# A change to a kernel

A Trainium2 kernel in raw Bass. Each change is traced through the code before it is run; then its result is given, and at the end why.

## The inputs

From the reference program:

~~~python
kernel_name = 'mk_flamingo_gated_d2_seqx_r4_9dbcd0'
~~~

The reference program's inputs, by name, type and shape:

~~~text
x: float32 [8, 512, 256]
ctx_1024: float32 [8, 512, 256]
g_xattn: float32 [2]
g_ffn: float32 [2]
L0_xattn_gamma_media: float32 [256]
L0_xattn_beta_media: float32 [256]
L0_xattn_gamma_lat: float32 [256]
L0_xattn_beta_lat: float32 [256]
L0_xattn_Wq: float32 [256, 1024]
L0_xattn_bq: float32 [1024]
L0_xattn_Wkv: float32 [256, 2048]
L0_xattn_bkv: float32 [2048]
L0_xattn_Wo: float32 [1024, 256]
L0_xattn_bo: float32 [256]
L0_ffn_Wg: float32 [256, 16]
L0_ffn_w1: float32 [16, 256, 1024]
L0_ffn_w2: float32 [16, 1024, 256]
L1_xattn_w_q: float32 [256, 256]
L1_xattn_w_k: float32 [256, 256]
L1_xattn_w_v: float32 [256, 256]
L1_xattn_w_o: float32 [256, 256]
L1_ffn_gate_w: float32 [8, 256]
L1_ffn_gate_bias: float32 [8]
L1_ffn_w1: float32 [8, 512, 256]
L1_ffn_w2: float32 [8, 256, 512]
L1_ffn_w3: float32 [8, 512, 256]
L1_ffn_sw1: float32 [512, 256]
L1_ffn_sw2: float32 [256, 512]
L1_ffn_sw3: float32 [512, 256]
~~~

## The kernel

This version passes the check below. Parts that the changes do not touch are left out, as marked.

~~~python
from contextlib import ExitStack
import numpy as np
import concourse.bass as bass
from concourse import mybir
ALU = mybir.AluOpType
ACT = mybir.ActivationFunctionType
AX = mybir.AxisListType
F32 = mybir.dt.float32
F32R = mybir.dt.float32r
I32 = mybir.dt.int32
P = 128
B, S, D = 8, 512, 256
TB = S // P
NT = B * TB
DC = D // P
# ... lines 16 to 19 left out
KV0 = 2 * S
KT0 = KV0 // P
# ... lines 22 to 35 left out
def layer0_attention(nc, t_in, K, tg, route, x1_dram, tables, qk_dram, blocks_dram):
    ident = K.ident
    with ExitStack() as ctx:
        def sb(name, shape, dt=F32):
            return ctx.enter_context(nc.sbuf_tensor("a_" + name, shape, dt))
        def sem(name):
            return ctx.enter_context(nc.semaphore("a_" + name))
        w_stage = sb("w_stage", [P, 2, 2, DC, DH0])
        wqk = [sb("wqk_hi", [P, 2, 2, DC, DH0], F32R), sb("wqk_lo", [P, 2, 2, DC, DH0], F32R)]
        wv = [sb("wv_hi", [P, DC, INNER], F32R), sb("wv_lo", [P, DC, INNER], F32R)]
        wo = [sb("wo_hi", [P, H0, D], F32R), sb("wo_lo", [P, H0, D], F32R)]
        affine = sb("affine", [P, 4, D])
        bias = sb("bias", [P, H0, 3])
        tbo = sb("tbo", [P, D])
        x_in = sb("x_in", [P, 2 * TB, D])
        y = sb("y", [P, 2 * TB, D])
        stats = sb("stats", [P, 2 * TB, 6])
        mv = sb("mv", [P, 2 * TB, 2])
        var = sb("var", [P, 2 * TB])
        rstd = sb("rstd", [P, 2 * TB])
        vtmp = sb("vtmp", [P, TB])
        consts = sb("consts", [P, 4])
        x_acc = route.x_acc
        kvT = [sb("kvT_hi", [P, DC, KV0], F32R), sb("kvT_lo", [P, DC, KV0], F32R)]
        zero = sb("zero", [P, 1024])
        blank = sb("blank", [P, RT, WIDE])
        zT = zero[:].rearrange("p (c n) -> p c n", c=DC)
        qT = [sb("qT_hi", [P, 2, S], F32R), sb("qT_lo", [P, 2, S], F32R)]
        kT = [sb("kT_hi", [P, 2, KV0], F32R), sb("kT_lo", [P, 2, KV0], F32R)]
        v = [sb("v_hi", [P, KT0, 2 * DH0], F32R), sb("v_lo", [P, KT0, 2 * DH0], F32R)]
        neg_max = sb("neg_max", [P, TB])
        row_sum = sb("row_sum", [P, 2, TB])
# ... lines 68 to 74 stand in the diff
        ps_s = ctx.enter_context(nc.psum_tensor("a_scores", [P, 2, KV0], F32))
        loaded = sem("loaded")
        lat_affine, media_affine, bias_load, wv_load, wo_load = (
            sem(name) for name in ("lat_affine", "media_affine", "bias_load", "wv_load", "wo_load"))
        cleared = sem("cleared")
        w_load = [sem("w_load_A"), sem("w_load_B")]
        w_split = sem("w_split")
        big_hi = sem("big_hi")
        wv_lo_done, wo_lo_done = sem("wv_lo_done"), sem("wo_lo_done")
        pool_step = sem("pool_step")
        set_up = sem("set_up")
        x_load = sem("x_load")
        stats_ready = sem("stats_ready")
        rstd_ready = sem("rstd_ready")
        y_ready = sem("y_ready")
        pj_full = sem("pj_full")
        pj_out = sem("pj_out")
        hi_done = sem("hi_done")
        s_full = sem("s_full")
        max_done = sem("max_done")
        exp_done = sem("exp_done")
# ... lines 96 to 102 stand in the diff
        aggr_done = sem("aggr_done")
        acc_init = sem("acc_init")
        stored = sem("stored")
        (x_d, ctx_d, g_x, g_f, gm, bm, gl, bl, wq_d, bq_d, wkv_d, bkv_d, wo_d, bo_d) = t_in
        xv = x_d.rearrange("b (t p) d -> p b t d", p=P)
        cv = ctx_d.rearrange("b (t p) d -> p b t d", p=P)
        x1v = x1_dram.rearrange("b (t p) d -> p b t d", p=P)
        wq_v = wq_d.rearrange("(c p) (h d) -> p h c d", p=P, d=DH0)
        wk_v = wkv_d[:, 0:INNER].rearrange("(c p) (h d) -> p h c d", p=P, d=DH0)
        wv_v = wkv_d[:, INNER:].rearrange("(c p) n -> p c n", p=P)
# ... lines 113 to 118 stand in the diff
        def by_query(side, qt):
            return side[:, :, qt * P:(qt + 1) * P].rearrange("p k (a j) -> p k a j", a=4)
        def from_blocks(view):
            return view.rearrange("p (a k j) -> p k a j", a=4, k=KT0)
        def at(v4, i):
            return v4[:, bass.ds(i, 1)].rearrange("p o t d -> p (o t) d")
        FIRST = (("pro", 2), ("pro", 3), ("qk", 0), ("pro", 0), ("pro", 1), ("qk", 1), ("qk", 2))
# ... lines 126 to 142 stand in the diff
            if n == 0:
                steps = [step for step in steps if step[0] not in ("fin", "out") and step not in (("left", 3), ("right", 3))]
                steps.insert(steps.index(("qk", 2)) + 1, ("tb", 0))
            return steps
        def is_use(step):
            return step[0] in TURNS + ("qk", "v", "out", "pro", "zt", "lg", "cn", "tb") or step == ("fin", 1)
        def highs(step):
            return step[0] in TURNS + ("qk", "v", "pro") or step == ("fin", 1)
        START, HIGH_START, FIN_DONE, OUT_DONE, KEYS_DONE, TURNED, LAID = [7], [7], {}, {}, {0: 7}, {}, {}
        ROUTED = {}
        for n in range(B * H0):
            uses = [step for step in plan(n // 8, n % 8 // 2, n % 2) if is_use(step)]
            if ("qk", 2) in uses:
                KEYS_DONE[n + 1] = START[n] + max(uses.index(("qk", 1)), uses.index(("qk", 2))) + 1
            for j in range(1, 4, 2):
                if ("pro", j) in uses:
                    LAID[n, j // 2] = START[n] + uses.index(("pro", j)) + 1
            for qt in range(2, TB):
                if ("right", qt) in uses:
                    TURNED[n - (qt == 3), qt] = START[n] + uses.index(("right", qt)) + 1
            for use in (("zt", 1), ("lg", 0), ("cn", 0)):
                if use in uses:
                    ROUTED[use, n // 8 - 1] = START[n] + uses.index(use) + 1
# ... lines 166 to 181 left out
        def _(sp):
            dma = nc.sync.dma_start
            def load_x(b):
                dma(x_in[:, TB:, :], at(xv, b)).then_inc(x_load, 16)
            def load_ctx(b):
                dma(x_in[:, 0:TB, :], at(cv, b)).then_inc(x_load if b else media_affine, 16)
            def load_w(n, h, par):
                dma(w_stage[:, par, 0], at(wq_v, h)).then_inc(w_load[par], 16)
                dma(w_stage[:, par, 1], at(wk_v, h)).then_inc(w_load[par], 16)
            def load_row(i, row, sem_of):
                dma(affine[:, i], row.rearrange("(o d) -> o d", o=1).to_broadcast([P, D])).then_inc(sem_of, 16)
# ... lines 193 to 199 left out
            with nc.allow_non_contiguous_dma(reason="columns of biases, once"):
                dma(bias[:, :, 0], bq_d.rearrange("(h p) -> p h", p=P)).then_inc(bias_load, 16)
                dma(bias[:, :, 1], bkv_d[0:INNER].rearrange("(h p) -> p h", p=P)).then_inc(bias_load, 16)
                dma(bias[:, :, 2], bkv_d[INNER:].rearrange("(h p) -> p h", p=P)).then_inc(loaded, 16)
            load_w(1, 1, 1)
            dma(tbo[:], bo_d.rearrange("(o d) -> o d", o=1).to_broadcast([P, D])).then_inc(loaded, 16)
            dma(route.wg[:], route.wg_d.rearrange("(c p) e -> p c e", p=P)).then_inc(loaded, 16)
            sp.wait_ge(w_split, 1)
            load_w(2, 2, 0)
            sp.wait_ge(w_split, 2)
            load_w(3, 3, 1)
            zero_d = tables[0].rearrange("(p k r) d -> p k (r d)", p=P, r=1024 // D)
            blank_d = tables[1].rearrange("(j p t) d -> p j (t d)", p=P, t=RT)
            def clear(n):
                if n == 0:
                    sp.wait_ge(set_up, 1)
                    sp.wait_ge(K.filled, 11)
                some = zero_d[:, n * ZEROS // 8:(n + 1) * ZEROS // 8]
                if some.shape[1]:
                    dma(some, zero[:].rearrange("p (o n) -> p o n", o=1).to_broadcast([P, some.shape[1], 1024])).then_inc(cleared, 16)
                some = blank_d[:, n * NR // 8:(n + 1) * NR // 8]
                dma(some, blank[:].rearrange("p (o t) d -> p o (t d)", o=1).to_broadcast([P, some.shape[1], RT * WIDE])).then_inc(cleared, 16)
                par, c, empty = n // 4, n // 2 % 2, (32, 96)[n % 2]
                q_none = qk_dram[par, 0, c, empty:empty + 16].rearrange("r (j k) n -> r j (k n)", k=2)
# ... lines 224 to 243 stand in the diff
                    if b:
                        sp.wait_ge(pj_out, OUT_DONE[8 * b - 1])
                        dma(at(x1v, b - 1), x_acc[:, (b - 1) % 2]).then_inc(stored, 16)
                    if b < B - 1:
                        sp.wait_ge(acc_init, b + 1)
                        load_x(b + 1)
                        load_ctx(b + 1)
            for b in range(B):
                for hp in range(4):
                    step(b, hp, 0)
                    step(b, hp, 1)
            sp.wait_ge(stored, 16 * (B - 1))
            sp.wait_ge(cleared, N_CLEARED)
        @block.gpsimd
        def _(pool):
            g = nc.gpsimd
            K.fill(nc, pool)
            for i, value in enumerate((-0.5, EPS, DH0 ** -0.5, 0.0)):
                g.memset(consts[:, i:i + 1], value).then_inc(pool_step, 1)
            g.memset(flat(blank[:]), 0.0).then_inc(K.filled, 1)
            pool.wait_ge(K.filled, 10)
            g.iota(blank[:, :, D:D + 1].rearrange("p t o -> p (t o)").bitcast(I32), pattern=[[P, RT]], base=B * S,
# ... lines 266 to 298 left out
            def spread_ctx():
                pool.wait_ge(stats_ready, 2)
                g.tensor_tensor(rstd[:, 0:TB], var[:, 0:TB], const(0, [P, TB]), ALU.pow).then_inc(rstd_ready, 1)
            def normalise(b, half):
                tiles = slice(half * TB, half * TB + TB)
                every = [P, TB, D]
                gamma = affine[:, 2 * half:2 * half + 1].to_broadcast(every)
                beta = affine[:, 2 * half + 1:2 * half + 2].to_broadcast(every)
                std = rstd[:, tiles].rearrange("p (t o) -> p t o", o=1).to_broadcast(every)
                done = 8 + 6 * (b - 1) + (0 if half else 3)
                pool.wait_ge(rstd_ready, b + 2)
                g.tensor_tensor(y[:, tiles], x_in[:, tiles], mv[:, tiles, 0:1].to_broadcast(every), ALU.subtract).then_inc(scaled, 1)
                pool.wait_ge(scaled, done + 1)
                g.tensor_tensor(y[:, tiles], y[:, tiles], gamma, ALU.mult).then_inc(scaled, 1)
                pool.wait_ge(scaled, done + 2)
                g.tensor_tensor(y[:, tiles], y[:, tiles], std, ALU.mult).then_inc(scaled, 1)
                pool.wait_ge(scaled, done + 3)
                g.tensor_tensor(y[:, tiles], y[:, tiles], beta, ALU.add).then_inc(y_ready, 4)
            pool.wait_ge(pool_step, 4)
            inverse_std(0)
            split_w(0, 0, 32)
            spread_ctx()
            split_w(1, 1, 32)
# ... lines 322 to 328 stand in the diff
                if n + 2 < 8 * B:
                    split_w(n + 2, par, 32 * (4 * b + hp) + 64)
                if (hp, par) == (0, 1) and b:
                    route_inverse_std(route, pool, b - 1)
                if (hp, par) == (1, 1) and b < B - 1:
# ... lines 334 to 339 stand in the diff
                        pool.wait_ge(media_affine, 48)
                    normalise(b + 1, 2 - hp)
                if (hp, par) == (3, 1) and b:
                    if b == 1:
                        pool.wait_ge(cleared, N_CLEARED)
                    route_scatter(route, pool, b - 1)
            def pair(b, hp):
                step(b, hp, 0)
                step(b, hp, 1)
            batches(pool, pair)
        @block.scalar
        def _(act):
            a = nc.scalar.activation
            dma = nc.scalar.dma_start
            dma(tg[:, 0:2], g_x.rearrange("(o d) -> o d", o=1).to_broadcast([P, 2])).then_inc(wv_load, 16)
            dma(tg[:, 2:4], g_f.rearrange("(o d) -> o d", o=1).to_broadcast([P, 2])).then_inc(wv_load, 16)
            act.wait_ge(wv_load, 32)
            a(tg[:], tg[:], ACT.Tanh).then_inc(big_hi, 1)
            act.wait_ge(x_load, 16)
            act.wait_ge(media_affine, 48)
            act.wait_ge(lat_affine, 32)
            dma(wv_in.rearrange("p (c n) -> p c n", c=DC), wv_v).then_inc(wv_load, 16)
            def use_bank(use, u, bank, n, par, b):
                kind, j = use
                src = pj[:, bank, :]
                if not highs(use):
                    return
                if use == ("qk", 0) and n < 0:
                    act.wait_ge(set_up, 2)
                act.wait_ge(pj_full, u + 1)
                if kind == "qk":
                    i = min(j, 1)
                    a(qk_dst(0, j, 1 - par), src, ACT.Identity, bias=bias[:, (n + 1) % H0, i:i + 1]).then_inc(hi_done, 1)
                elif kind == "v":
                    a(flat(v[0][:, 2 * j:2 * j + 2, :]), src, ACT.Copy).then_inc(hi_done, 1)
                elif kind in TURNS:
                    half = TURNS.index(kind)
                    a(pT[0][:, 4 * half:4 * half + 4, j * P:(j + 1) * P], src.rearrange("p (k q) -> p k q", k=4), ACT.Copy).then_inc(hi_done, 1)
                elif kind == "pro":
                    c, half = j % 2, j // 2
                    a(kvT[0][:, c, half * S:(half + 1) * S], src, ACT.Copy).then_inc(hi_done, 1)
                else:
                    a(oT[0][:], src, ACT.Copy).then_inc(hi_done, 1)
            def staged_high(n, t):
                act.wait_ge(turned_back[t], 64 * n + 64)
# ... lines 385 to 394 stand in the diff
                use_bank(use, u, u % RING, -1, 1, 0)
                if use == ("pro", 1):
                    dma(wo_in.rearrange("p (h n) -> p h n", n=D), wo_v).then_inc(wo_load, 16)
                    act.wait_ge(wv_load, 48)
                    a(flat(wv[0][:]), wv_in, ACT.Copy).then_inc(big_hi, 1)
            def step(b, hp, par):
                n = 8 * b + 2 * hp + par
                u = START[n]
                late = None
                steps = [at for at in plan(b, hp, par) if at[0] != "tr"]
                for (kind, j), following in zip(steps, steps[1:] + [None]):
                    if kind == "scores" and following[0] not in ("fin", "scores"):
                        late = j
                        continue
                    if kind == "scores":
                        exp(n, j, par)
                    elif kind == "hi":
                        staged_high(n, j)
                    elif is_use((kind, j)):
                        use_bank((kind, j), u, u % RING, n, par, b + 1)
                        u += 1
                    if late is not None and kind != "left":
                        exp(n, late, par)
                        late = None
                    if n == 1 and (kind, j) == ("scores", 1):
# ... lines 420 to 426 stand in the diff
                step(b, hp, 1)
            batches(act, pair)
            for i, use in enumerate((("left", 3), ("right", 3), ("fin", 1))):
                use_bank(use, START[8 * B] + i, (START[8 * B] + i) % RING, 8 * B, 0, 0)
        @block.vector
        def _(dve):
            ve = nc.vector
            def lo(out, ps, hi_ap, bias_ap=None):
                if bias_ap is None:
                    return ve.tensor_tensor(out, ps, hi_ap.bitcast(F32), ALU.subtract)
                return ve.scalar_tensor_tensor(out, ps, bias_ap, hi_ap.bitcast(F32), ALU.add, ALU.subtract)
            def use_bank(use, u, k, bank, n, par, b):
                kind, j = use
                src = pj[:, bank, :]
                if highs(use):
                    dve.wait_ge(hi_done, k + 1)
                else:
                    dve.wait_ge(pj_full, u + 1)
                if kind == "qk":
                    i = min(j, 1)
                    lo(qk_dst(1, j, 1 - par), src, qk_dst(0, j, 1 - par), bias[:, (n + 1) % H0, i:i + 1]).then_inc(pj_out, 1)
                elif kind == "v":
                    lo(flat(v[1][:, 2 * j:2 * j + 2, :]), src, flat(v[0][:, 2 * j:2 * j + 2, :])).then_inc(pj_out, 1)
# ... lines 450 to 459 left out
                        dve.wait_ge(pj_out, u)
                        dve.wait_ge(acc_init, (n - 1) // 8 + 1)
                        dve.wait_ge(inv_done, n)
                    for t in range(2):
                        tile = x_acc[:, (n - 1) // 8 % 2, 2 * j + t]
                        last = ve.scalar_tensor_tensor(tile, src[:, t * D:(t + 1) * D], inv_sum[:, 1 - par, 2 * j + t:2 * j + t + 1], tile, ALU.mult, ALU.add)
                    last.then_inc(pj_out, 1)
                elif kind == "tb":
                    dve.wait_ge(loaded, 16 * N_CONST)
                    ve.tensor_tensor(tbo[:], tbo[:], src[:, 0:D], ALU.add).then_inc(pj_out, 1)
                    dve.wait_ge(pj_out, u + 1)
                    dve.wait_ge(big_hi, 1)
                    ve.tensor_scalar(tbo[:], tbo[:], tg[:, 0:1], None, ALU.mult).then_inc(set_up, 1)
                elif kind == "zt":
                    if n // 8 == 1 and j == 0:
                        dve.wait_ge(cleared, N_CLEARED)
                    ve.tensor_copy(zT[:, j], src).then_inc(pj_out, 1)
                elif kind == "lg":
                    ve.tensor_copy(flat(route.logits[:]), src[:, 0:TB * E0]).then_inc(pj_out, 1)
                elif kind == "cn":
                    ve.tensor_copy(flat(route.counts[:]), src[:, 0:2 * TB * E0]).then_inc(pj_out, 1)
                else:
                    lo(oT[1][:], src, oT[0][:]).then_inc(pj_out, 1)
# ... lines 483 to 491 stand in the diff
            def row_max(n, qt):
                dve.wait_ge(s_full, 4 * n + qt + 1)
                ve.tensor_reduce(neg_max[:, qt:qt + 1], ps_s[:, qt % 2, :], AX.X, ALU.max, negate=True).then_inc(max_done, 1)
            def invert_sums(n, par):
                dve.wait_ge(exp_done, 4 * n + 4)
                ve.reciprocal(inv_sum[:, par, :], row_sum[:, par, :]).then_inc(inv_done, 1)
            def first_statistics(half):
                done, tiles = 4 * (1 - half), slice(half * TB, half * TB + TB)
                for t in range(half * TB, half * TB + TB):
                    ve.bn_stats(stats[:, t, :], x_in[:, t, :]).then_inc(bn_done, 1)
                for i in range(TB):
                    dve.wait_ge(bn_done, done + i + 1)
                    ve.bn_aggr(mv[:, half * TB + i, :], stats[:, half * TB + i, :]).then_inc(aggr_done, 1)
                dve.wait_ge(aggr_done, done + TB)
                spread = flat(mv[:, tiles, 1:2])
                ve.tensor_scalar(var[:, tiles], spread, EPS, None, ALU.add).then_inc(stats_ready, 1)
            def statistics(b, part):
                T = 2 * TB
                if part == 0:
                    dve.wait_ge(x_load, 32 * b + 16)
                for t in ((0, 1, 2), (3, 4, 5), (6, 7))[part]:
                    if t:
# ... lines 514 to 562 left out
            def step(b, hp, par):
# ... lines 564 to 569 left out
                for kind, j in plan(b, hp, par):
# ... lines 571 to 602 left out
                    elif after == ("scores", 2):
                        if at == (0, 1) and not b:
                            dve.wait_ge(big_hi, 3)
                            ve.scalar_tensor_tensor(flat(wo[1][:]), wo_in, tg[:, 0:1], flat(wo[0][:]).bitcast(F32), ALU.mult, ALU.subtract).then_inc(wo_lo_done, 1)
# ... lines 607 to 610 left out
                        elif at == (2, 0) and b:
                            route_number(route, dve, b - 1)
                            route_choose(route, dve, b - 1)
                        elif at == (3, 0) and b:
                            route_number_rows(route, dve, b - 1)
                    elif after == ("scores", 3):
                        if at == (3, 1) and b:
                            route_locate(route, dve, b - 1)
                            route_keep(route, dve, b - 1)
            def pair(b, hp):
                step(b, hp, 0)
                step(b, hp, 1)
            batches(dve, pair)
            n, u = 8 * B, START[8 * B]
            invert_sums(n - 1, 1)
            for i, use in enumerate((("left", 3), ("right", 3), ("fin", 1), ("out", 0), ("out", 1))):
                use_bank(use, u + i, HIGH_START[n] + i, (u + i) % RING, n, 0, 0)
        @block.tensor
        def _(pe):
            t = nc.tensor
            def free_bank(u):
                if u >= RING:
                    pe.wait_ge(pj_out, u - RING + 1)
# ... lines 634 to 640 stand in the diff
                return last
            def use_bank(use, u, bank, n, par, b, hp):
                kind, j = use
                dst = pj[:, bank, :]
                if kind == "qk" and (n, int(j != 1)) in LAID:
                    pe.wait_ge(pj_out, LAID[n, int(j != 1)])
                if kind == "qk" and j == 0:
                    pe.wait_ge(w_split, n + 2)
                elif kind == "v" and j == 0:
                    pe.wait_ge(wv_lo_done, 1)
                elif kind == "tb":
                    pe.wait_ge(loaded, 16 * N_CONST)
                    pe.wait_ge(wo_load, 16)
                elif kind == "out" and j == 0:
                    pe.wait_ge(wo_lo_done, 1)
                    pe.wait_ge(pj_out, FIN_DONE[n - 1])
                elif kind == "lg":
                    pe.wait_ge(pj_out, ROUTED[("zt", 1), n // 8 - 1])
                elif kind == "pro" and j in (2, 0):
                    pe.wait_ge(y_ready, 8 * b + (4 if j == 2 else 8))
                elif kind == "left":
                    pe.wait_ge(exp_done, 4 * (n - (j == 3)) + j + 1)
                if use != ("fin", 1):
                    free_bank(u)
                if kind == "qk":
                    span = (slice(S, KV0), slice(0, S), slice(S, KV0))[j]
# ... lines 667 to 680 left out
                elif kind in TURNS:
                    for k in range(4):
                        kt = 4 * TURNS.index(kind) + k
                        last = t.transpose(dst[:, k * P:(k + 1) * P], prob[:, j, kt * P:(kt + 1) * P], ident[:])
# ... lines 685 to 712 left out
            for u, use in enumerate(FIRST):
                if use == ("qk", 0):
                    pe.wait_ge(pj_out, 2)
                elif use == ("qk", 1):
# ... lines 717 to 735 left out
            for i, use in enumerate((("left", 3), ("right", 3), ("fin", 0), ("fin", 1), ("out", 0), ("out", 1))):
# ... lines 737 to 755 left out
def normalise_and_score(nc, name, x_dram, wg_d, E, K, mv, z, x, ffn, logits):
    with ExitStack() as ctx:
        def sb(n, shape, dt=F32):
            return ctx.enter_context(nc.sbuf_tensor(name + n, shape, dt))
        def sem(n):
            return ctx.enter_context(nc.semaphore(name + n))
# ... lines 762 to 902 left out
class Route:
    def __init__(self, nc, ctx, K, tg, z, x_acc, wg_d, rows_d, route_row, route_w):
        def sb(name, shape, dt=F32):
            return ctx.enter_context(nc.sbuf_tensor("r_" + name, shape, dt))
        def sem(name):
            return ctx.enter_context(nc.semaphore("r_" + name))
        self.nc, self.K, self.tg, self.z, self.x_acc, self.wg_d, self.rows_d = nc, K, tg, z, x_acc, wg_d, rows_d
# ... lines 910 to 982 left out
def route_keep(r, dve, b):
# ... lines 984 to 993 left out
    ve.scalar_tensor_tensor(r.route_w[:, tiles], r.gate[:], r.tg[:, 2:3], r.valid[:], ALU.mult, ALU.mult).then_inc(r.step, 1)
# ... lines 995 to 1022 left out
def layer0_experts(nc, route, x1_dram, d_in, w1_d, w2_d, d_out, K):
    with ExitStack() as ctx:
        def sb(name, shape, dt=F32):
            return ctx.enter_context(nc.sbuf_tensor("e_" + name, shape, dt))
        def sem(name):
            return ctx.enter_context(nc.semaphore("e_" + name))
        def psum(name, banks):
            return ctx.enter_context(nc.psum_tensor("e_" + name, [P, banks, BANK], F32))
# ... lines 1031 to 1048 left out
        def steps(eng, step):
# ... lines 1050 to 1061 left out
        def _(sp):
# ... lines 1063 to 1083 left out
            steps(sp, step)
            sp.wait_ge(x1_stored, 16)
        @block.gpsimd
        def _(pool):
# ... lines 1088 to 1098 left out
            steps(pool, step)
# ... lines 1100 to 1104 left out
        def _(act):
# ... lines 1106 to 1136 left out
            steps(act, step)
        @block.vector
        def _(dve):
# ... lines 1140 to 1183 left out
            steps(dve, step)
            result(E0 - 1, E0 // 2 - 1, 1)
        @block.tensor
        def _(pe):
# ... lines 1188 to 1231 left out
            steps(pe, step)
# ... lines 1233 to 1239 left out
def layer1_attention(nc, x1_dram, ctx_d, wqT_d, wkT_d, wvT_d, woT_d, route_row, route_w, d_out, tg, x3_dram, result_mv, qk_dram, K):
    with ExitStack() as ctx:
        def sb(name, shape, dt=F32):
            return ctx.enter_context(nc.sbuf_tensor("c_" + name, shape, dt))
        def sem(name):
            return ctx.enter_context(nc.semaphore("c_" + name))
        prob = sb("prob", [P, KT1, 2, S])
        spare = prob[:].rearrange("p k o n -> p (k o) n")
# ... lines 1248 to 1282 left out
        staged = [sem("staged0"), sem("staged1")]
# ... lines 1284 to 1307 left out
        STAGED = {name: j for j, name in enumerate(name for name in names if name[0] in "qk")}
# ... lines 1309 to 1313 left out
        def turned(ap):
# ... lines 1315 to 1323 left out
        def _(sp):
            dma = nc.sync.dma_start
            def load_x(b):
                dma(x[:, b % 4], xv[:, b]).then_inc(x_load[b % 2], 16)
            def load_ctx(b):
                dma(c_in[:], cv[:, b]).then_inc(c_load, 16)
            def keep(kind, c, b):
# ... lines 1331 to 1336 left out
                for odd in range(2):
                    half = stage[64 * odd:64 * odd + 64, side].bitcast(F32)
                    dma(rows[odd][:, 0:4:3] if kind == "k" else rows[odd][:, 0:2], half).then_inc(staged[side], 16)
                    dma(rows[odd][:, 1] if kind == "k" else rows[odd][:, 3], half[:, 0]).then_inc(staged[side], 16)
            def set_rows(quarter, b):
# ... lines 1342 to 1344 left out
                for kind in "qk":
                    number = STAGED[kind, c, b]
                    sp.wait_ge(staged[number % 2], 64 * (number // 2) + 64)
                for kind, rows in enumerate((q_rows, k_rows)):
                    dma(rows[:, 2 * quarter:2 * quarter + 2].bitcast(F32), qk_dram[b % 2, kind, c][:, pairs]).then_inc(rows_set[quarter], 16)
            def set_max(g):
                sp.wait_ge(x_out, TURN["max", g % 4, g // 4] + 1)
                pairs = slice(2 * (g % 4), 2 * (g % 4) + 2)
                for odd in range(2):
                    for part in range(2):
                        at = 64 * odd + 32 + part
                        dma(q_rows[at:at + 1, pairs].bitcast(F32), max_rows[part][2 * odd:2 * odd + 2, g % 2].bitcast(F32)).then_inc(max_set[g % 2], 16)
            def store(b):
                sp.wait_ge(x_out, TURN["out", 1, b] + 1)
                dma(x3v[:, b], x[:, b % 4]).then_inc(stored, 16)
            load_x(0)
            load_ctx(0)
            for i, w in enumerate((wqT_d, wkT_d, wvT_d)):
                dma(w_in[:, i], w.rearrange("(c p) n -> p c n", p=P)).then_inc(w_load, 16)
            dma(wo_in, woT_d.rearrange("(c p) n -> p c n", p=P)).then_inc(w_load, 16)
# ... lines 1365 to 1413 left out
        def _(pool):
# ... lines 1415 to 1437 left out
            def prob_low(n, kt):
                pool.wait_ge(hi_act, 3 * n + kt)
                g.tensor_tensor(flat(pT[1][:, kt - 1]), flat(prob[:, kt]), flat(pT[0][:, kt - 1]).bitcast(F32), ALU.subtract).then_inc(lo_pool, 1)
# ... lines 1441 to 1468 left out
        def _(act):
# ... lines 1470 to 1475 left out
            def project_high(kind, c, b):
                name = (kind, c, b)
                number = STAGED[name]
                if number >= 2:
                    act.wait_ge(staged[number % 2], 64 * (number // 2))
# ... lines 1481 to 1500 left out
            def exp(n, kt):
# ... lines 1502 to 1506 left out
                a(flat(prob[:, kt]), flat(ps_s[:]), ACT.Exp).then_inc(exp_done, 1)
            def prob_high(n, kt):
# ... lines 1509 to 1511 left out
                a(flat(pT[0][:, kt - 1]), flat(prob[:, kt]), ACT.Copy).then_inc(hi_act, 1)
# ... lines 1513 to 1584 left out
        def _(dve):
# ... lines 1586 to 1618 left out
            def finish(i, b):
                f = 8 * b + i
                name = ("fin", i, b)
                src = turned(side(name))
# ... lines 1623 to 1630 left out
            def project_out(i, b):
# ... lines 1632 to 1634 left out
                ve.scalar_tensor_tensor(part, side(name), tg[:, 1:2], part, ALU.mult, ALU.add).then_inc(x_out, 1)
# ... lines 1636 to 1659 left out
            for kind in range(2):
                for odd in range(2):
                    dve.wait_ge(w_hi, 2 * kind + odd + 1)
                    high, low = by_column(w_qk[0], kind, odd), by_column(w_qk[1], kind, odd)
# ... lines 1664 to 1667 left out
                    lo(low, by_row(kind, odd), high).then_inc(w_lo, 1)
# ... lines 1669 to 1750 left out
        def _(pe):
# ... lines 1752 to 1766 left out
            def project(kind, c, b, some=range(DC)):
# ... lines 1768 to 1772 left out
                w, cols = "qk".index(kind), slice(c * P, (c + 1) * P)
# ... lines 1774 to 1795 left out
            def turn_sums(i, b):
                pe.wait_ge(o_copied, 8 * b + i + 1)
                dst = turned(side_bank(("fin", i, b)))
# ... lines 1799 to 1843 left out
            def first_values(n):
# ... lines 1845 to 1849 left out
                for odd in range(2):
                    last = t_.matmul(ps_v[0:VW, n % 2], window(n, 0, odd).bitcast(F32), prob[:, 0, odd], start=odd == 0, stop=False)
# ... lines 1852 to 1946 left out
NR = (TOP * B * S + E1 * (R1 - 1)) // R1
RT = R1 // P
FT1 = F1 // P
WIDE = D + 2
def layer1_gate(nc, x3_dram, result_mv, wg_d, bias_d, K, tg, z, acc, ffn, rows, weight, tile_expert):
    with ExitStack() as ctx:
        def sb(name, shape, dt=F32):
            return ctx.enter_context(nc.sbuf_tensor("g_" + name, shape, dt))
        def sem(name):
            return ctx.enter_context(nc.semaphore("g_" + name))
# ... lines 1957 to 1994 left out
        def _(dve):
# ... lines 1996 to 2016 left out
            for c, hot in enumerate((one, two)):
# ... lines 2018 to 2020 left out
                then(ve.tensor_scalar(kept, total[:], tg[:, 3:4], None, ALU.mult))
# ... lines 2022 to 2038 left out
class SharedWeights:
    def __init__(self, nc, ctx, shared):
        def sem(name):
            return ctx.enter_context(nc.semaphore("m_" + name))
# ... lines 2043 to 2047 left out
def layer1_experts(nc, K, w1_d, w3_d, w2_d, ffn, z, acc, rows, weight, tile_expert, tg, rows_in, out_dram):
    with ExitStack() as ctx:
        def sb(name, shape, dt=F32):
            return ctx.enter_context(nc.sbuf_tensor("m_" + name, shape, dt))
        def sem(name):
            return ctx.enter_context(nc.semaphore("m_" + name))
# ... lines 2054 to 2098 left out
        def _(sp):
            dma = nc.sync.dma_start
            def load(slot, j, src):
                dma(w_in[:, slot, j].rearrange("p (c f) -> p c f", c=src.shape[1]), src).then_inc((w2_load if j == 2 else w_load)[slot], 16)
            def expert(j):
                return sp.value_load(tile_expert[0:1, j:j + 1], min_val=0, max_val=E1 - 1)
            def load_rows(n):
# ... lines 2106 to 2108 left out
                dma(row_in[:, j % SIDES].rearrange("p t d -> p (t d)"), in_v[:, j]).then_inc(row_load[n % 2], 16)
            def keep(n):
                sp.wait_ge(o_out, n + 1)
                dma(out_v[:, n], acc[:, tokens(n)]).then_inc(kept, 16)
# ... lines 2113 to 2125 left out
            for j in range(NA, NS):
                dma(out_v[:, j], acc[:, RT * j:RT * j + RT]).then_inc(kept, 16)
# ... lines 2128 to 2151 left out
            for j in range(NA, NS):
                dma(acc[:, RT * j:RT * j + RT], out_v[:, j]).then_inc(back, 16)
        @block.gpsimd
        def _(pool):
            def low(m, j):
                pool.wait_ge(w_hi, high(m, j))
                nc.gpsimd.tensor_tensor(w[1][:, m % 2, j], w_in[:, m % 2, j], w[0][:, m % 2, j].bitcast(F32), ALU.subtract).then_inc(w_lo, 1)
# ... lines 2159 to 2178 left out
            for n, count in enumerate((5, 5, 6, 5, 5, 6)):
# ... lines 2180 to 2184 left out
                if n in (3, 4):
                    low(1, n - 3)
            for n in range(NA, FIRST):
                low(number(n + 1), 0)
                low(number(n + 1), 1)
# ... lines 2190 to 2245 left out
        def _(dve):
# ... lines 2247 to 2263 left out
            def result(n):
# ... lines 2265 to 2272 left out
                else:
                    both = flat(acc[:, tokens(n)])
                    ve.scalar_tensor_tensor(both, flat(ps_o[:, n % 2]), tg[:, 3:4], both, ALU.mult, ALU.add).then_inc(o_out, 1)
# ... lines 2276 to 2359 left out
class Constants:
    def __init__(self, nc, ctx):
        def sb(name, shape, dt=F32):
            return ctx.enter_context(nc.sbuf_tensor("k_" + name, shape, dt))
# ... lines 2364 to 2366 left out
        self.before = sb("before", [P, P])
# ... lines 2368 to 2382 left out
        g.affine_select(out=self.before[:], in_=self.before[:], compare_op=ALU.is_gt, fill=0.0, base=0,
                        pattern=[[1, P]], channel_multiplier=-1).then_inc(step, 1)
        g.tensor_copy(self.iota[:], self.iota_i[:]).then_inc(step, 1)
        pool.wait_ge(step, 8)
        g.tensor_copy(self.ident_r[:], self.ident[:]).then_inc(step, 1)
def flamingo(nc, t_in, out):
    with ExitStack() as ctx:
        def dram(name, shape):
            return nc.dram_tensor(name, shape, F32).ap()
        K = Constants(nc, ctx)
        tg = ctx.enter_context(nc.sbuf_tensor("tg", [P, 4], F32))
        x1, x3 = dram("x1_dram", (B, S, D)), dram("x3_dram", (B, S, D))
        rows0_in, rows0_out = dram("rows0_in_dram", (E0 * C0, D)), dram("rows0_out_dram", (E0 * C0, D))
        rows1_in = dram("rows1_in_dram", (NR * R1, WIDE))
        qk = dram("qk_dram", (2, 2, DC, P, 4, S))
        result_mv = ctx.enter_context(nc.sbuf_tensor("result_mv", [P, NT, 2], F32))
        with ExitStack() as routed:
            route_row = routed.enter_context(nc.sbuf_tensor("route_row", [P, NT], I32))
            route_w = routed.enter_context(nc.sbuf_tensor("route_w", [P, NT], F32))
            with ExitStack() as routing:
                x_acc = routing.enter_context(nc.sbuf_tensor("x_acc", [P, 2, TB, D], F32))
                z = routing.enter_context(nc.sbuf_tensor("z0", [P, TB, D], F32))
                route = Route(nc, routing, K, tg, z, x_acc, t_in["L0_ffn_Wg"], rows0_in, route_row, route_w)
# ... lines 2406 to 2412 stand in the diff
        rows = ctx.enter_context(nc.sbuf_tensor("rows", [P, TOP, NT], I32))
        weight = ctx.enter_context(nc.sbuf_tensor("weight", [P, NT], F32))
        tile_expert = ctx.enter_context(nc.sbuf_tensor("tile_expert", [P, NR], I32))
        with ExitStack() as normalised:
            z = normalised.enter_context(nc.sbuf_tensor("z", [P, NT, WIDE], F32))
            acc = normalised.enter_context(nc.sbuf_tensor("acc", [P, NT, D], F32))
            ffn = SharedWeights(nc, normalised, (t_in["L1_ffn_sw1"], t_in["L1_ffn_sw3"], t_in["L1_ffn_sw2"]))
            layer1_gate(nc, x3, result_mv, t_in["L1_ffn_gate_w"], t_in["L1_ffn_gate_bias"], K, tg, z, acc, ffn, rows, weight, tile_expert)
            layer1_experts(nc, K, t_in["L1_ffn_w1"], t_in["L1_ffn_w3"], t_in["L1_ffn_w2"],
                           ffn, z, acc, rows, weight, tile_expert, tg, rows1_in, out)
def kernel(**inputs):
    import concourse.bacc as bacc
    from concourse.bass_utils import run_bass_kernel_spmd
    arrays = {k: np.asarray(v) for k, v in inputs.items()}
    for name in arrays:
        if name.startswith(("L1_xattn_w", "L1_ffn_w", "L1_ffn_sw")) or name == "L1_ffn_gate_w":
            arrays[name] = arrays[name].swapaxes(-1, -2)
    arrays = {k: np.ascontiguousarray(v) for k, v in arrays.items()}
    nc = bacc.Bacc("TRN2", target_bir_lowering=False, num_devices=1)
    t_in = {k: nc.dram_tensor(k + "_in", v.shape, mybir.dt.from_np(v.dtype), kind="ExternalInput").ap() for k, v in arrays.items()}
    out = nc.dram_tensor("out", (B, S, D), F32, kind="ExternalOutput").ap()
    flamingo(nc, t_in, out)
    r = run_bass_kernel_spmd(nc, [{k + "_in": v for k, v in arrays.items()}], core_ids=[0])
    return r.results[0]["out"]
~~~

## The check

Each version is built for the chip and then run in the instruction-level simulator with its race detector on. The run must end, and the outputs must be finite and agree with the reference within bounds. A version can fail by a data race, a semaphore race, a deadlock, NaN or inf, wrong values, a read of memory that it has not written, or a refusal by the build. The simulator fills memory that was never written with NaN and refuses most reads of bytes that still belong to an earlier tile.

## Change 1, to the kernel above

~~~diff
--- before.py
+++ after.py
@@ -68,7 +68,7 @@
         inv_sum = sb("inv_sum", [P, 2, TB])
         prob = sb("prob", [P, TB, KV0])
         turned = sb("turned", [P, KV0])
-        staged = [turned[:], prob[:, 1, :]]
+        staged = [turned[:], prob[:, 1, :], prob[:, 2, :]]
         pT = [sb("pT_hi", [P, KT0, S], F32R), sb("pT_lo", [P, KT0, S], F32R)]
         oT = [sb("oT_hi", [P, S], F32R), sb("oT_lo", [P, S], F32R)]
         pj = ctx.enter_context(nc.psum_tensor("a_pj", [P, RING, BANK], F32))
@@ -96,7 +96,7 @@
         inv_done = sem("inv_done")
         block_turned = sem("block_turned")
         turned_out = sem("turned_out")
-        turned_back = [sem("turned_back_0"), sem("turned_back_1")]
+        turned_back = [sem("turned_back_" + str(t)) for t in range(3)]
         turned_hi, turned_lo = sem("turned_hi"), sem("turned_lo")
         scaled = sem("scaled")
         bn_done = sem("bn_done")
@@ -113,6 +113,7 @@
         wo_v = wo_d.rearrange("(h p) n -> p h n", p=DH0)
         N_CONST = 3
         TURNS = ("left", "right")
+        TILES = 3
         wv_in, wo_in = x_acc[:].rearrange("p a t d -> p (a t d)"), flat(y[:])
         ZEROS = tables[0].shape[0] * D // (P * 1024)
         N_CLEARED = 16 * sum(1 for n in range(8) if (n + 1) * ZEROS // 8 > n * ZEROS // 8) + 16 * 8 * 3
@@ -126,17 +127,17 @@
         def plan(b, hp, par):
             n = 8 * b + 2 * hp + par
             if par == 0:
-                steps = "scores0 turn3 qk0 qk1 scores1 tr0 fin0 tr1 scores2 fin1 hi0 scores3 qk2 v0 v1 hi1 v2 out0 turn2 v3 out1"
+                steps = "scores0 turn3 qk0 qk1 scores1 tr0 fin0 tr1 scores2 tr2 fin1 scores3 qk2 v0 hi0 v1 v2 hi1 out0 v3 out1 hi2"
             elif hp == 1 and b:
-                steps = "scores0 turn3 qk0 zt0 scores1 tr0 fin0 tr1 scores2 fin1 hi0 zt1 scores3 lg0 qk1 qk2 out0 turn2 hi1 out1"
+                steps = "scores0 turn3 qk0 zt0 zt1 scores1 tr0 fin0 tr1 scores2 tr2 fin1 scores3 lg0 qk1 qk2 hi0 out0 hi1 out1 hi2"
             elif hp == 2 and b:
-                steps = "scores0 turn3 qk0 scores1 tr0 fin0 tr1 scores2 fin1 hi0 cn0 scores3 qk1 qk2 out0 turn2 hi1 out1"
+                steps = "scores0 turn3 qk0 scores1 tr0 fin0 tr1 scores2 tr2 fin1 cn0 scores3 qk1 qk2 hi0 out0 hi1 out1 hi2"
             elif hp < 3:
-                steps = "scores0 turn3 qk0 scores1 tr0 fin0 tr1 scores2 fin1 hi0 scores3 qk1 qk2 out0 turn2 hi1 out1"
+                steps = "scores0 turn3 qk0 scores1 tr0 fin0 tr1 scores2 tr2 fin1 scores3 qk1 qk2 hi0 out0 hi1 out1 hi2"
             elif b < B - 1:
-                steps = "scores0 turn3 pro2 scores1 pro3 scores2 pro0 tr0 fin0 tr1 scores3 fin1 qk0 pro1 hi0 qk2 out0 qk1 turn2 hi1 out1"
+                steps = "scores0 turn3 pro2 scores1 pro3 scores2 pro0 tr0 fin0 tr1 scores3 tr2 fin1 qk0 pro1 qk2 out0 hi0 qk1 hi1 out1 hi2"
             else:
-                steps = "scores0 turn3 scores1 tr0 fin0 tr1 scores2 fin1 hi0 scores3 out0 turn2 hi1 out1"
+                steps = "scores0 turn3 scores1 tr0 fin0 tr1 scores2 tr2 fin1 scores3 hi0 out0 hi1 out1 hi2"
             for qt in "23":
                 steps = steps.replace("turn" + qt, "left" + qt + " right" + qt)
             steps = [(step[:-1], int(step[-1])) for step in steps.split()]
@@ -224,20 +225,25 @@
                 dma(q_none, zero[0:16].rearrange("p (o n) -> p o n", o=1).to_broadcast([16, 2, 1024])).then_inc(cleared, 16)
                 k_ones = qk_dram[par, 1, c, empty:empty + 16].rearrange("r j (k n) -> r (j k) n", n=P)
                 dma(k_ones, K.ones[0:16].rearrange("p (o n) -> p o n", o=1).to_broadcast([16, 16, P])).then_inc(cleared, 16)
+            def write_blocks(n, t):
+                sp.wait_ge(block_turned, TILES * n + t + 1)
+                dma(blocks_dram[t], turned[:] if t == 0 else prob[:, 0, :]).then_inc(turned_out, 16)
             def regroup(n, t):
-                sp.wait_ge(block_turned, 2 * n + t + 1)
-                dma(blocks_dram[t], turned[:] if t == 0 else prob[:, 0, :]).then_inc(turned_out, 16)
-                sp.wait_ge(turned_out, 32 * n + 16 * t + 16)
+                sp.wait_ge(turned_out, 16 * (TILES * n + t + 1))
                 rows = blocks_dram[t].rearrange("(a i) (c f) -> c i a f", a=4, c=4)
                 for c in range(4):
                     dma(staged[t][32 * c:32 * c + 32].rearrange("i (a f) -> i a f", a=4), rows[c]).then_inc(turned_back[t], 16)
             def step(b, hp, par):
                 n, h = 8 * b + 2 * hp + par, (2 * hp + par + 4) % H0
+                write_blocks(n, 0)
+                write_blocks(n, 1)
                 regroup(n, 0)
+                regroup(n, 1)
+                write_blocks(n, 2)
+                regroup(n, 2)
                 if n + 4 < 8 * B:
                     sp.wait_ge(w_split, n + 3)
                     load_w(n + 4, h, par)
-                regroup(n, 1)
                 if b == 0:
                     clear(n)
                 if (hp, par) == (0, 1):
@@ -322,7 +328,7 @@
             pool.wait_ge(big_hi, 2)
             g.tensor_tensor(flat(wv[1][:]), wv_in, flat(wv[0][:]).bitcast(F32), ALU.subtract).then_inc(wv_lo_done, 1)
             def low(n, t):
-                pool.wait_ge(turned_hi, 2 * n + t + 1)
+                pool.wait_ge(turned_hi, TILES * n + t + 1)
                 g.tensor_tensor(by_query(pT[1], t), from_blocks(staged[t]), by_query(pT[0], t).bitcast(F32), ALU.subtract).then_inc(turned_lo, 1)
             def step(b, hp, par):
                 n = 8 * b + 2 * hp + par
@@ -334,6 +340,7 @@
                     inverse_std(b + 1)
                 low(n, 0)
                 low(n, 1)
+                low(n, 2)
                 if b < B - 1 and (hp, par) in ((1, 1), (2, 1)):
                     if b == 0 and hp == 1:
                         pool.wait_ge(lat_affine, 32)
@@ -385,10 +392,10 @@
                 a(by_query(pT[0], t), from_blocks(staged[t]), ACT.Copy).then_inc(turned_hi, 1)
             def exp(n, qt, par):
                 act.wait_ge(max_done, 4 * n + qt + 1)
-                if n and qt >= 2:
+                if n and qt >= TILES:
                     act.wait_ge(pj_full, TURNED[n - 1, qt])
-                elif n and qt == 1:
-                    act.wait_ge(turned_lo, 2 * n)
+                elif n and qt:
+                    act.wait_ge(turned_lo, TILES * (n - 1) + qt + 1)
                 a(prob[:, qt, :], ps_s[:, qt % 2, :], ACT.Exp, bias=neg_max[:, qt:qt + 1],
                   accum_out=row_sum[:, par, qt:qt + 1]).then_inc(exp_done, 1)
             for u, use in enumerate(FIRST):
@@ -420,7 +427,7 @@
                         act.wait_ge(big_hi, 1)
                         act.wait_ge(wo_load, 16)
                         a(flat(wo[0][:]), wo_in, ACT.Identity, scale=tg[:, 0:1]).then_inc(big_hi, 1)
-                    if b and (hp, par) == (2, 0) and (kind, j) == ("right", 2):
+                    if b and (hp, par) == (2, 0) and (kind, j) == ("right", 3):
                         route_exponentials(route, act, b - 1)
             def pair(b, hp):
                 step(b, hp, 0)
@@ -483,9 +490,11 @@
             def turn_blocks(n, t):
                 dve.wait_ge(exp_done, 4 * n + t + 1)
                 if t == 0 and n:
-                    dve.wait_ge(turned_lo, 2 * n - 1)
+                    dve.wait_ge(turned_lo, TILES * (n - 1) + 1)
                 elif t == 1:
-                    dve.wait_ge(block_turned, 2 * n + 1)
+                    dve.wait_ge(block_turned, TILES * n + 1)
+                elif t == 2:
+                    dve.wait_ge(turned_out, 16 * (TILES * n + 2))
                 out = turned[:] if t == 0 else prob[:, 0, :]
                 ve.transpose(out.rearrange("p (c k j) -> p k c j", c=4, k=KT0),
                              prob[:, t, :].rearrange("p (k c j) -> p k c j", k=KT0, c=4)).then_inc(block_turned, 1)
@@ -634,7 +643,7 @@
             def finish(n, par, bank, part):
                 if part == 0:
                     pe.wait_ge(pj_out, TURNED[n, 3])
-                    pe.wait_ge(turned_lo, 2 * n + 2)
+                    pe.wait_ge(turned_lo, TILES * n + TILES)
                 for kt in range(4 * part, 4 * part + 4):
                     d = slice(par * DH0, (par + 1) * DH0)
                     last = mm3(t, pj[:, bank, :], v[0][:, kt, d], v[1][:, kt, d], pT[0][:, kt, :], pT[1][:, kt, :], kt == 0, kt == KT0 - 1)
@@ -2406,7 +2415,7 @@
                 layer0_attention(nc, tuple(t_in[n] for n in (
                     "x", "ctx_1024", "g_xattn", "g_ffn", "L0_xattn_gamma_media", "L0_xattn_beta_media", "L0_xattn_gamma_lat",
                     "L0_xattn_beta_lat", "L0_xattn_Wq", "L0_xattn_bq", "L0_xattn_Wkv", "L0_xattn_bkv", "L0_xattn_Wo", "L0_xattn_bo")),
-                    K, tg, route, x1, (rows0_in, rows1_in), qk, dram("blocks_dram", (2, P, KV0)))
+                    K, tg, route, x1, (rows0_in, rows1_in), qk, dram("blocks_dram", (3, P, KV0)))
                 layer0_experts(nc, route, x1, rows0_in, t_in["L0_ffn_w1"], t_in["L0_ffn_w2"], rows0_out, K)
             layer1_attention(nc, x1, t_in["ctx_1024"], t_in["L1_xattn_w_q"], t_in["L1_xattn_w_k"], t_in["L1_xattn_w_v"],
                              t_in["L1_xattn_w_o"], route_row, route_w, rows0_out, tg, x3, result_mv, qk, K)
~~~

### Trace

1. The diff, in order.
   - `staged` gains `prob[:, 2, :]`, and `turned_back` becomes three semaphores.
   - `TILES = 3` is added, and `plan` drops `turn2`, adds `tr2` and `hi2`, and moves the `hi` and `zt1` steps.
   - On SP, `regroup` is split into `write_blocks` and `regroup`. `step` issues writes 0 and 1, regroups 0 and 1, write 2, regroup 2.
   - Pool: `low` counts by 3 and `low(n, 2)` is added.
   - ACT: `exp` waits `turned_lo` for tiles 1 and 2, and the route hook moves to `("right", 3)`.
   - DVE: `turn_blocks` has a `t == 2` case that waits on `turned_out`.
   - PE: `finish` waits `turned_lo` at 3n+3. `blocks_dram` grows to 3 blocks of [P, KV0].

2. Third scratch tile. `turn_blocks(n, 2)` reads `prob[:, 2]` after `exp_done >= 4n+3` and writes `prob[:, 0]`. Does the write of tile 1 still read `prob[:, 0]`? DVE waits `turned_out >= 16*(3n+2)`; at n = 0 that is 32. Writes 0 and 1 give exactly 32, and write 2 cannot be issued before `block_turned >= 3`, which comes from this transpose. The value is full for both, so the wait closes the question.

3. `exp(n+1, 0)` overwrites `prob[:, 0]` with no wait of its own on the writes. ACT has run `hi2` of step n earlier in its queue, which waits `turned_back[2] >= 64n+64`. SP issued those four DMAs only after `turned_out >= 16*(3n+3)`, so the read of `prob[:, 0]` has ended.

4. `exp(n, 1)` waits `turned_lo >= 3(n-1)+2` and `exp(n, 2)` waits 3(n-1)+3. At n = 1 these are 2 and 3, at n = 63 they are 188 and 189. Pool increments in the order low 0, 1, 2 per step, so each names the subtraction that last reads that tile. `exp(n, 3)` uses `TURNED[n-1, 3]`, filled from `right3` of step n. Qt 2 is no longer looked up. `turn_blocks(n, 0)` waits 3(n-1)+1, the last reader of `turned`. These agree.

5. `pT`: is `hi0` ahead of the PE reads of head n-1? In every plan with `fin1`, the `hi` steps come later, and ACT's own `use_bank(("fin", 1))` waits `pj_full` of that product. Pool's low half comes after `turned_hi`. PE's `finish` for head n waits 3n+3, which is low 2 of step n; it stands in step n+1, after ACT's `hi2`. No reversal appears.

6. Deadlock in the new schedule. DVE at `tr2` of step n needs SP to issue write 1, which needs only `block_turned >= 3n+2`, already made by `tr1`, and SP finished with step n-1. Step n-1 of SP waits `w_split` n+2, made at the head of Pool's step n-1, before its lows. SP can issue write 2 after regroup 0 and 1, whose waits need only DMAs. In the last plan `scores3 hi0` delays `exp(n, 3)` past `hi0`; that needs only `turned_back[0]`, so it is harmless. In the `hp == 3` plan `exp(n, 2)` runs after `pro0`, ahead of `tr2`. No cycle among the printed waits. The route hook's body is left out, as are the DVE hooks at some positions, so its move cannot be fully judged.

7. SP's new order, n = 0:
   - `sp.wait_ge(block_turned, 1)`, then DMA `turned` to `blocks_dram[0]`, `turned_out` += 16.
   - `sp.wait_ge(block_turned, 2)`, then DMA `prob[:, 0, :]` to `blocks_dram[1]`, `turned_out` += 16.
   - `regroup(0, 0)`: `sp.wait_ge(turned_out, 16)`.
   Is write 0 certain to be complete when write 1 is issued? `block_turned` 2 comes from `turn_blocks(0, 1)`, which waits `exp_done >= 2` and `block_turned >= 1`. Neither waits on `turned_out`. So both DMAs can be in flight on one semaphore, and nothing separates them.

8. Can 16 be met without write 0? The Trainium skill's page "DMA: Bandwidth & Descriptors" states that a DMA's 16 comes from up to 16 engines that finish independently. It adds that two in-flight DMAs sharing one semaphore can satisfy the earlier wait before the earlier data landed, and that completion is not FIFO per issuing engine. With 10 of write 0 and 6 of write 1 the wait at 16 passes. `regroup(0, 0)` then reads `blocks_dram[0]` before all of it is written, and overwrites `turned` while write 0 may still read it.
   At n = 5 the wait is 16*16 = 256. Base 240 is full, and both new DMAs can contribute to the next 16. At n = 63 the wait is 3040 over a base of 3024, with the same pair. It recurs on all 64 trips.

9. The removed code had, within one `regroup`, DMA then `wait_ge(turned_out, 32n+16t+16)` before the next write could be issued, so only one increment source existed at a time. The diff keeps a partial threshold but removes that separation. Other printed DMA waits take whole groups: `turned_back` 64 for four, `media_affine` 48 for three, `wv_load` 32 then 48 with a wait between. Nothing in the printed code relies on an intermediate value of several in-flight DMAs.

10. `regroup(n, 1)` at 16*(3n+2) and `regroup(n, 2)` at 16*(3n+3) are full counts. Write 2 is issued after the wait of regroup 1. `turned_back` has a separate semaphore per tile, with four DMAs and a wait at 64 per trip; the next trip's group for tile 0 is issued after `turn_blocks(n+1, 0)`, which required `turned_lo`, hence ACT's wait. These are clean. SBUF does not grow and the third DRAM block is [P, KV0] as indexed.

11. Weighing. The slot reuse, the counts by three and the queue orders close on printed lines. The moved route hook stays open on unseen lines. The one fault followed to its end is `regroup(n, 0)` waiting on `turned_out` at 16*(3n+1) with two writes outstanding. It exists by construction from the first head, and the resulting overlap on `turned` and `blocks_dram[0]` follows from the same ambiguous wait. The forecast is a semaphore race on `turned_out`; the residual chance is that the detector treats one queue's DMAs as completing in order.

Verdict before the run: it fails with a semaphore race (chance of passing: 13 in 100).

### Result

The version failed with a semaphore race.

~~~text
SemaphoreRace: SP (I-78) waits for semaphore $132 a_turned_out >= 16, which can be met by SP (I-74) (incremented it to 16) and also by SP (I-76) (incremented it to 32): on hardware the wait may pass after either.
~~~

## Trying a fix

Trace steps 7 and 8 found this fault: I-78 is the wait in `regroup(0, 0)` for 16, I-74 and I-76 are block writes 0 and 1. A repair must make each threshold count one block's writes; one semaphore per tile does so and keeps both writes outstanding.

~~~diff
--- before.py
+++ after.py
@@ -96,5 +96,5 @@
         inv_done = sem("inv_done")
         block_turned = sem("block_turned")
-        turned_out = sem("turned_out")
+        turned_out = [sem("turned_out_" + str(t)) for t in range(3)]
         turned_back = [sem("turned_back_" + str(t)) for t in range(3)]
         turned_hi, turned_lo = sem("turned_hi"), sem("turned_lo")
@@ -228,7 +228,7 @@
             def write_blocks(n, t):
                 sp.wait_ge(block_turned, TILES * n + t + 1)
-                dma(blocks_dram[t], turned[:] if t == 0 else prob[:, 0, :]).then_inc(turned_out, 16)
+                dma(blocks_dram[t], turned[:] if t == 0 else prob[:, 0, :]).then_inc(turned_out[t], 16)
             def regroup(n, t):
-                sp.wait_ge(turned_out, 16 * (TILES * n + t + 1))
+                sp.wait_ge(turned_out[t], 16 * n + 16)
                 rows = blocks_dram[t].rearrange("(a i) (c f) -> c i a f", a=4, c=4)
                 for c in range(4):
@@ -495,5 +495,5 @@
                     dve.wait_ge(block_turned, TILES * n + 1)
                 elif t == 2:
-                    dve.wait_ge(turned_out, 16 * (TILES * n + 2))
+                    dve.wait_ge(turned_out[1], 16 * n + 16)
                 out = turned[:] if t == 0 else prob[:, 0, :]
                 ve.transpose(out.rearrange("p (c k j) -> p k c j", c=4, k=KT0),
~~~

Each semaphore gets 16 per head, and its next write is issued after the waits for 16n+16: SP waits itself, and for tile 1 DVE's wait precedes the `block_turned` count that SP needs. DVE still covers the read of `prob[:, 0]`. Two more semaphores are taken from the pool. The main remaining risk is a second fault hidden so far, above all at the moved route hook, whose partners are left out. Chance of passing: 71 in 100.

The patched version deadlocked.

~~~text
DeadlockException: Deadlock detected!
simulate(): machine quiescent with 38 timeline(s) still parked — deadlock:
  core 0 I-10443: parked on DeviceAcquire { device: Engine { engine: PE, component: WAIT_STAGE }, role: OTHER, parts: DeviceParts { mask: 65535, mode: 0 } }
  core 0 I-10443: parked on SemWait { wait: SyncWait { sync_type: semaphore, id: 129, ant_name: Some("a_exp_done"), wait_mode: sem_ge_imm, wait_value: Some(50), wait_reg: None }, receive_overhead_ns: 29 }
  core 0 I-10444: parked on DeviceAcquire { device: Engine { engine: PE, component: WAIT_STAGE }, role: OTHER, parts: DeviceParts { mask: 65535, mode: 0 } }
  core 0 I-10445: parked on DeviceAcquire { device: Engine { engine: PE, component: WAIT_STAGE }, role: OTHER, parts: DeviceParts { mask: 65535, mode: 0 } }
[cut]
~~~

### A second try, on top of the first

The semaphore race is gone and a deadlock that it hid now shows; the message is cut after its PE lines. PE waits for `a_exp_done` 50, the increment of `exp(12, 1)`: four per head, and n = 12 is b = 1, hp 2, par 0. There ACT runs `exp(12, 0)` after `("right", 3)`, then the moved `route_exponentials`, and only later `exp(12, 1)`. The hook likely waits for DVE's `route_relate`, which stands after `("tr", 0)`; DVE reaches that only past `qk0`, whose `use_bank` waits for the `hi_done` of ACT's `qk0`, and that stands behind the hook. That closes a cycle. The old `("right", 2)` stood after all four score steps, between `out0` and `v3`. The change dropped that step and moved the hook to the front. It needs a later step that is still in the plan; `("out", 0)` is next to the old place, after all four `exp` calls.

~~~diff
--- before.py
+++ after.py
@@ -428,5 +428,5 @@
                         act.wait_ge(wo_load, 16)
                         a(flat(wo[0][:]), wo_in, ACT.Identity, scale=tg[:, 0:1]).then_inc(big_hi, 1)
-                    if b and (hp, par) == (2, 0) and (kind, j) == ("right", 3):
+                    if b and (hp, par) == (2, 0) and (kind, j) == ("out", 0):
                         route_exponentials(route, act, b - 1)
             def pair(b, hp):
~~~

At `("out", 0)` ACT has issued all four `exp` calls and the high parts of `qk1` and `qk2`, so DVE can pass `tr1`, `tr2` and its score hooks before ACT stops. `hi0` and `hi1` ahead of it need only the SP transfers fed by `tr0` and `tr1`. The loop visits every `out` step, so the hook runs once per batch. The risk left is in the unseen route bodies, or a later fault that the simulation had not reached. Chance of passing: 80 in 100.

The patched version passed the check.

The run confirms that the three semaphores and the hook at `("out", 0)` together pass; the first try had tested the semaphores alone and met the deadlock, the hook's move was not tested alone, and the patched version was not run on a chip. The first try says that a repair must make each threshold count one block's writes, which is too strict: `regroup(n, 0)` could also wait for both writes, at 16*(3n+2). Both faults are cured. Both block writes can still be in flight together, and of the change only the hook's place at `("right", 3)` is given up; the cost is two more semaphores. That `route_exponentials` waits for `route_relate` was a guess at left-out lines: the pass fits it but does not name the wait.

## Why change 1 failed

The rule that decides the race is in the message and in the Trainium skill's page "DMA: Bandwidth & Descriptors": the engines of a DMA finish independently, so with two DMAs in flight on one semaphore an early part of the second can fill the first one's count. Before the change each `regroup` waited for its own write before the next was issued.

For the deadlock the rule is queue order: a wait early in one engine's queue must not need work that another engine reaches only after a later entry of that queue. The hook's late place in `plan` had protected it.

A chip would be harmed by the race: the regroup could read unwritten parts of `blocks_dram[0]` and overwrite `turned` while write 0 still reads it (not run).

The trace in hindsight. The forecast before the change's run was right, and steps 7 and 8 decided it. Recounted, the thresholds of steps 7 and 8 hold. Step 9 names what protected the earlier kernel.

The result settles the doubt in step 11 about the detector: for a wait on a semaphore that two DMAs in flight raise, it does not take one queue's DMAs as completing in order. Step 6 left the moved `route_exponentials` hook open because lines are left out. The first run stopped at the race and could not settle it; the run of the first try did, with a deadlock in the step that holds the hook. The patched version places the hook at `("out", 0)` and passes.

To carry over. When DMA issues are hoisted above the wait that separated them, check each threshold on their shared semaphore: every DMA whose increment is ordered neither after the wait nor after the increments that the wait counts must be counted by it too, or must use another semaphore. When a hook moves in one engine's queue, check that nothing it waits for needs a later entry of that queue.
